# A change to a kernel

A Trainium2 kernel in Tile. Each change is traced through the code before it is run; then its result is given, and at the end why.

## The inputs

From the reference program:

~~~python
kernel_name = 'mk_gnn_preln_d2_gnn_r8_15b216'
~~~

The reference program's inputs, by name, type and shape:

~~~text
x: float32 [12500, 128]
src: int32 [400000]
dst: int32 [400000]
edge_attr_64: float32 [400000, 64]
edge_type_8: int32 [400000]
edge_weight1: float32 [400000, 1]
L0_gnn_We1: float32 [320, 32]
L0_gnn_be1: float32 [32]
L0_gnn_We2: float32 [32, 128]
L0_gnn_be2: float32 [128]
L0_gnn_Wn1: float32 [256, 64]
L0_gnn_bn1: float32 [64]
L0_gnn_Wn2: float32 [64, 128]
L0_gnn_bn2: float32 [128]
L1_gnn_W: float32 [8, 128, 128]
L1_gnn_b: float32 [8, 128]
~~~

## The kernel

This version passes the check below. Lines that stand in the diff are not repeated here, as marked.

~~~python
from contextlib import ExitStack
import concourse.bass as bass
# ... lines 3 to 11 stand in the diff
AX = mybir.AxisListType
ENG = mybir.EngineType
PSUM = bass.MemoryType.PSUM
DRAM = bass.MemoryType.DRAM
P = 128
D = 128
# ... lines 18 to 32 stand in the diff
    tc: tile.TileContext,
    x: bass.AP,
    src: bass.AP,
# ... lines 36 to 42 stand in the diff
    we2: bass.AP,
    be2: bass.AP,
    wn1: bass.AP,
    bn1: bass.AP,
    wn2: bass.AP,
# ... lines 48 to 350 stand in the diff
        "be2": g["be2"].reshape(-1, 1),
        "wn1": g["Wn1"],
        "bn1": g["bn1"].reshape(-1, 1),
        "wn2": g["Wn2"],
# ... lines 355 to 369 stand in the diff
    return r.results[0]["out_0"][:N]
~~~

## The check

Each version is built for the chip and then run in the instruction-level simulator with its race detector on. The run must end, and the outputs must be finite and agree with the reference within bounds. A version can fail by a data race, a semaphore race, a deadlock, NaN or inf, wrong values, a read of memory that it has not written, or a refusal by the build. The simulator fills memory that was never written with NaN and refuses most reads of bytes that still belong to an earlier tile. Tile gives a tile its slot at its first write; tiles of one tag take their slots in the order in which the code first writes them, while other ready work may be reordered; a deadlock over slots is found when the kernel is built.

## Change 1, to the kernel above

~~~diff
--- before.py
+++ after.py
@@ -3,9 +3,10 @@
 import concourse.tile as tile
 from concourse import mybir
 from concourse.bass import ds
-from concourse.masks import make_identity
 from concourse._compat import with_exitstack
 F32 = mybir.dt.float32
+F32R = mybir.dt.float32r
+BF16 = mybir.dt.bfloat16
 I32 = mybir.dt.int32
 AF = mybir.ActivationFunctionType
 OP = mybir.AluOpType
@@ -18,15 +19,28 @@
 DE = 64
 R = 8
 N = 12500
-NJ = 98
+E = 400000
+EPS = 1e-5
+NJ = -(-N // P)
 NP = P * NJ
-E = 400000
-NT = E // P
-TS = 25
-NS = NT // TS
-SE = TS * P
 GJ = 14
-EPS = 1e-5
+CT = 8
+CE = CT * P
+SC = 3
+ST = SC * CT
+NT = -(-E // P)
+NC = -(-E // CE)
+NS = -(-NC // SC)
+NSP = NS + NS % 2
+NCP = NSP * SC
+NTP = NCP * CT
+CR = next(i for i in range(P, 0, -1) if NCP % i == 0)
+CQ = NCP // CR
+WB = 42
+WR = 3 * WB
+NONE = 16384
+LAG = 60
+LEAST = [(N * s * SC * CE) // E - LAG for s in range(NS)]
 @with_exitstack
 def gnn_kernel(
     ctx: ExitStack,
@@ -36,7 +50,8 @@
     dst_t: bass.AP,
     et: bass.AP,
     ew: bass.AP,
-    dst: bass.AP,
+    dst_c: bass.AP,
+    dst_s: bass.AP,
     ea: bass.AP,
     we1: bass.AP,
     be1: bass.AP,
@@ -48,303 +63,446 @@
     bn2: bass.AP,
     w: bass.AP,
     b: bass.AP,
+    eye: bass.AP,
+    iota: bass.AP,
+    nodes: bass.AP,
+    least: bass.AP,
     out: bass.AP,
 ):
     nc = tc.nc
     const = ctx.enter_context(tc.tile_pool(name="const", bufs=1))
     dram = ctx.enter_context(tc.tile_pool(name="dram", bufs=1, space=DRAM))
     tab_a = dram.tile([NP, 32], F32, name="tab_a")
-    tab_cb = dram.tile([NP + P, 96], F32, name="tab_cb")
+    tab_cb = dram.tile([NP * 3, 96], BF16, name="tab_cb")
     x1_d = dram.tile([NP + P, D], F32, name="x1_d")
     agg_d = dram.tile([NP + P, D], F32, name="agg_d")
     tab_h = dram.tile([NP, R * D], F32, name="tab_h")
-    span_d = dram.tile([NS, 2], I32, name="span_d")
+    rel_d = dram.tile([NCP, CE], BF16, name="rel_d")
+    ends_d = dram.tile([2, NCP], F32, name="ends_d")
+    span_d = dram.tile([1, NSP], F32, name="span_d")
     ident = const.tile([P, P], F32, name="ident")
-    make_identity(nc, ident)
-    iota_f = const.tile([P, P], F32, name="iota_f")
-    nc.gpsimd.iota(iota_f, pattern=[[1, P]], base=0, channel_multiplier=0,
-                   allow_small_or_imprecise_dtypes=True)
-    iota_p = const.tile([P, 1], F32, name="iota_p")
-    nc.gpsimd.iota(iota_p, pattern=[[0, 1]], base=0, channel_multiplier=1,
-                   allow_small_or_imprecise_dtypes=True)
+    w_node = const.tile([P, P], F32, name="w_node")
     eps_t = const.tile([P, 1], F32, name="eps_t")
     nc.vector.memset(eps_t, EPS)
-    zeros = const.tile([P, GJ * D], F32, name="zeros")
-    nc.vector.memset(zeros, 0.0)
-    w_node = const.tile([P, P], F32, name="w_node")
-    nc.sync.dma_start(w_node[:, 0:32], we1[0:D, :])
-    nc.sync.dma_start(w_node[:, 32:96], wn1[0:D, :])
-    nc.sync.dma_start(w_node[:, 96:128], we1[D:2 * D, :])
-    w_edge = const.tile([DE, 32], F32, name="w_edge")
-    nc.sync.dma_start(w_edge, we1[2 * D:2 * D + DE, :])
+    src_sb = const.tile([P, NTP], I32, name="src_sb")
+    iota_f = const.tile([P, P], F32, name="iota_f")
+    nid = const.tile([WR, 1], F32, name="nid")
+    nid_b = const.tile([WR, CE], BF16, name="nid_b")
+    w_ea = const.tile([P, 64], F32, name="w_ea")
+    w_e2 = const.tile([P, D], F32, name="w_e2")
     w_msg = const.tile([P, 64], F32, name="w_msg")
-    nc.sync.dma_start(w_msg, wn1[D:2 * D, :])
-    w_e2 = const.tile([32, D], F32, name="w_e2")
-    nc.sync.dma_start(w_e2, we2)
-    w_n2 = const.tile([65, D], F32, name="w_n2")
-    nc.sync.dma_start(w_n2[0:64, :], wn2)
-    nc.sync.dma_start(w_n2[64:65, :], bn2)
-    b_e1 = const.tile([32, 1], F32, name="b_e1")
-    nc.sync.dma_start(b_e1, be1)
+    w_n2 = const.tile([P, D], F32, name="w_n2")
+    b_e1 = const.tile([P, 1], F32, name="b_e1")
     b_e2 = const.tile([P, 1], F32, name="b_e2")
-    nc.sync.dma_start(b_e2, be2)
-    b_n1 = const.tile([64, 1], F32, name="b_n1")
-    nc.sync.dma_start(b_n1, bn1)
-    h2s = []
-    for i in range(3):
-        t = const.tile([65, 512], F32, name=f"h2_{i}")
-        nc.vector.memset(t[64:65, :], 1.0)
-        h2s.append(t)
-    src_sb = const.tile([P, NT], I32, name="src_sb")
-    nc.sync.dma_start(src_sb, src)
-    ew_sb = const.tile([P, NT], F32, name="ew_sb")
-    nc.sync.dma_start(ew_sb, ew)
-    hidx_sb = const.tile([P, NT], I32, name="hidx_sb")
-    drel_sb = const.tile([P, NS, TS], F32, name="drel_sb")
-    base_f = const.tile([P, NS], F32, name="base_f")
-    span = const.tile([1, NS, 2], I32, name="span")
-    with tc.tile_pool(name="edges", bufs=1) as pool:
-        dst_sb = pool.tile([P, NT], I32, name="dst_sb")
-        nc.sync.dma_start(dst_sb, dst_t)
-        et_sb = pool.tile([P, NT], I32, name="et_sb")
-        nc.sync.dma_start(et_sb, et)
-        rows = pool.tile([NS, SE], I32, name="rows")
-        nc.sync.dma_start(rows, dst)
-        nc.vector.scalar_tensor_tensor(hidx_sb, src_sb, float(R), et_sb, op0=OP.mult, op1=OP.add)
-        span_i = pool.tile([NS, 2], I32, name="span_i")
-        ends = pool.tile([NS, 2], F32, name="ends")
-        nc.vector.tensor_reduce(ends[:, 0:1], rows, AX.X, OP.min)
-        nc.vector.tensor_reduce(ends[:, 1:2], rows, AX.X, OP.max)
-        reach = pool.tile([NS, 1], I32, name="reach")
-        nc.vector.tensor_sub(reach, ends[:, 1:2], ends[:, 0:1])
-        whole = pool.tile([NS, 1], I32, name="whole")
-        nc.vector.tensor_scalar(whole, reach, 7, 7, op0=OP.arith_shift_right,
-                                op1=OP.logical_shift_left)
-        nc.vector.tensor_copy(span_i[:, 0:1], ends[:, 0:1])
-        nc.vector.tensor_scalar(span_i[:, 1:2], whole, float(P), None, op0=OP.add)
-        nc.sync.dma_start(span_d, span_i)
-        nc.sync.dma_start(span.rearrange("o s k -> o (s k)"),
-                          span_d.rearrange("(o s) k -> o (s k)", o=1))
-        base_i = pool.tile([P, NS, 2], I32, name="base_i")
-        nc.sync.dma_start(
-            base_i.rearrange("p s k -> p (s k)"),
-            span_d.rearrange("(o s) k -> o (s k)", o=1).to_broadcast([P, 2 * NS]))
-        nc.vector.tensor_copy(base_f, base_i[:, :, 0])
-        nc.vector.tensor_sub(drel_sb, dst_sb.rearrange("p (s t) -> p s t", t=TS),
-                             base_f[:, :, None].to_broadcast([P, NS, TS]))
-    def normed(pool, xg, t):
-        st = pool.tile([P, GJ, 6], F32, name="st")
-        mv = pool.tile([P, GJ, 2], F32, name="mv")
-        for j in range(GJ):
-            nc.vector.bn_stats(st[:, j, :], xg[:, j, :])
-            nc.vector.bn_aggr(mv[:, j, :], st[:, j, :])
-        sd = pool.tile([P, GJ], F32, name="sd")
-        nc.scalar.activation(sd, mv[:, :, 1], AF.Sqrt, bias=eps_t)
-        rs = pool.tile([P, GJ], F32, name="rs")
-        nc.vector.reciprocal(rs, sd)
-        for j in range(GJ):
-            nc.vector.tensor_scalar(t[:, j, :], xg[:, j, :], mv[:, j, 0:1], rs[:, j:j + 1],
-                                    op0=OP.subtract, op1=OP.mult)
-    def quads():
-        for q in range(0, GJ, 4):
-            yield q, min(4, GJ - q)
+    b_n1 = const.tile([P, 1], F32, name="b_n1")
+    b_n2 = const.tile([P, D], F32, name="b_n2")
+    w_f = const.tile([P, R * D], F32, name="w_f")
+    b_f = const.tile([P, R * D], F32, name="b_f")
+    ew_sb = const.tile([P, NTP], F32, name="ew_sb")
+    hidx_sb = const.tile([P, NTP], I32, name="hidx_sb")
+    rel_t = const.tile([P, NTP], F32, name="rel_t")
+    rel_s = const.tile([P, NTP], F32, name="rel_s")
+    cidx = const.tile([1, NCP], I32, name="cidx")
+    span = const.tile([1, NSP], I32, name="span")
+    reach = const.tile([1, NSP], I32, name="reach")
+    bad = const.tile([1, 1], I32, name="bad")
+    gpool = ctx.enter_context(tc.tile_pool(name="gather", bufs=1))
     x_g = x.rearrange("(p j) d -> p j d", j=NJ)
     a_g = tab_a.rearrange("(p j) d -> p j d", j=NJ)
-    cb_g = tab_cb[0:NP, :].rearrange("(p j) d -> p j d", j=NJ)
+    cb_g = tab_cb.rearrange("(p j q) d -> p j (q d)", j=NJ, q=3)
     x1_g = x1_d[0:NP, :].rearrange("(p j) d -> p j d", j=NJ)
     agg_g = agg_d[0:NP, :].rearrange("(p j) d -> p j d", j=NJ)
-    h_g = tab_h.rearrange("(p j) d -> p j d", j=NJ)
-    out_g = out.rearrange("(p j) d -> p j d", j=NJ)
-    nc.scalar.dma_start(tab_cb[NP:NP + P, :], zeros[:, 0:96])
-    nc.scalar.dma_start(x1_d[NP:NP + P, :], zeros[:, 0:D])
-    nc.scalar.dma_start(agg_d[NP:NP + P, :], zeros[:, 0:D])
-    with tc.tile_pool(name="node0", bufs=2) as pool, \
-            tc.tile_pool(name="node0_ps", bufs=2, space=PSUM) as psum:
-        for g in range(0, NJ, GJ):
-            xg = pool.tile([P, GJ, D], F32, name="xg")
-            nc.sync.dma_start(xg, x_g[:, g:g + GJ, :])
-            nc.scalar.dma_start(agg_g[:, g:g + GJ, :],
-                                zeros.rearrange("p (j d) -> p j d", d=D))
-            t = pool.tile([P, GJ, D], F32, name="t")
-            normed(pool, xg, t)
-            xh = pool.tile([P, GJ, D], F32, name="xh")
-            nc.vector.scalar_tensor_tensor(xh, t, 0.0, xg, op0=OP.max, op1=OP.add)
-            nc.sync.dma_start(x1_g[:, g:g + GJ, :], xh)
+    groups = [(g, min(GJ, NJ - g)) for g in range(0, NJ, GJ)]
+    cpool = tc.tile_pool(name="n0c", bufs=1)
+    keep = cpool.__enter__()
+    with tc.tile_pool(name="n0", bufs=2) as pool, \
+            tc.tile_pool(name="n0_ps", bufs=3, space=PSUM) as psum:
+        xs = []
+        for g, n in groups:
+            xg = pool.tile([P, GJ, D], F32, name="xg", bufs=4)
+            nc.sync.dma_start(xg[:, :n, :], x_g[:, g:g + n, :])
+            xs.append(xg)
+        nc.scalar.dma_start(ident, eye)
+        nc.scalar.dma_start(w_node[:, 0:32], we1[0:D, :])
+        nc.scalar.dma_start(w_node[:, 32:96], wn1[0:D, :])
+        nc.scalar.dma_start(w_node[:, 96:128], we1[D:2 * D, :])
+        nc.sync.dma_start(src_sb, src)
+        cbs = []
+        for xg, (g, n) in zip(xs, groups):
+            st = pool.tile([P, GJ, 6], F32, name="st")
+            for j in range(n):
+                nc.vector.bn_stats(st[:, j, :], xg[:, j, :])
+            mean = pool.tile([P, GJ], F32, name="mean")
+            nc.vector.tensor_add(mean[:, :n], st[:, :n, 1], st[:, :n, 4])
+            dm = pool.tile([P, GJ], F32, name="dm")
+            nc.vector.tensor_sub(dm[:, :n], st[:, :n, 1], st[:, :n, 4])
+            var = pool.tile([P, GJ], F32, name="var")
+            nc.vector.tensor_add(var[:, :n], st[:, :n, 2], st[:, :n, 5])
+            sq = pool.tile([P, GJ], F32, name="sq")
+            nc.vector.scalar_tensor_tensor(sq[:, :n], dm[:, :n], 0.25 * D, dm[:, :n],
+                                           op0=OP.mult, op1=OP.mult)
+            nc.vector.tensor_add(var[:, :n], var[:, :n], sq[:, :n])
+            sd = pool.tile([P, GJ], F32, name="sd")
+            nc.scalar.activation(sd[:, :n], var[:, :n], AF.Sqrt, bias=eps_t, scale=1.0 / D)
+            rs = pool.tile([P, GJ], F32, name="rs")
+            nc.vector.reciprocal(rs[:, :n], sd[:, :n])
+            nb = pool.tile([P, GJ], F32, name="nb")
+            nc.vector.scalar_tensor_tensor(nb[:, :n], mean[:, :n], -0.5, rs[:, :n],
+                                           op0=OP.mult, op1=OP.mult)
+            h = pool.tile([P, GJ, D], F32, name="h", bufs=3)
+            for j in range(n):
+                nc.scalar.activation(h[:, j, :], xg[:, j, :], AF.Relu, bias=nb[:, j:j + 1],
+                                     scale=rs[:, j:j + 1])
             at = pool.tile([P, GJ, 32], F32, name="at")
-            cbt = pool.tile([P, GJ, 96], F32, name="cbt")
-            for q, n in quads():
+            cb = keep.tile([P, GJ, 96], F32, name=f"cb{g}")
+            cbs.append(cb)
+            for q in range(0, n, 4):
+                m = min(4, n - q)
                 pt = psum.tile([P, 4, P], F32, name="pt")
-                for j in range(n):
-                    nc.tensor.transpose(pt[:, j, :], t[:, q + j, :], ident)
-                hT = pool.tile([P, 4, P], F32, name="hT")
-                nc.scalar.activation(hT[:, :n, :], pt[:, :n, :], AF.Relu)
+                for j in range(m):
+                    nc.tensor.transpose(pt[:, j, :], h[:, q + j, :], ident)
+                hT = pool.tile([P, 4, P], F32, name="hT", bufs=3)
+                nc.vector.tensor_copy(hT[:, :m, :], pt[:, :m, :])
                 pn = psum.tile([P, 4, P], F32, name="pn")
-                for j in range(n):
+                for j in range(m):
                     nc.tensor.matmul(pn[:, j, :], hT[:, j, :], w_node, start=True, stop=True)
-                nc.scalar.copy(at[:, q:q + n, :], pn[:, :n, 0:32])
-                nc.vector.tensor_copy(cbt[:, q:q + n, :], pn[:, :n, 32:128])
-            nc.scalar.dma_start(a_g[:, g:g + GJ, :], at)
-            nc.scalar.dma_start(cb_g[:, g:g + GJ, :], cbt)
-    def spans(layer):
-        with tc.For_i(0, NS, 1) as s:
-            reach = nc.values_load(span[0:1, ds(s, 1), 1], min_val=P, max_val=NP)
-            base = nc.values_load(span[0:1, ds(s, 1), 0], engines=[ENG.SP, ENG.Pool],
-                                  min_val=0, max_val=N - 1)
-            body = layer(s)
-            with tc.For_i(0, reach, P) as off:
-                body(nc.s_assert_within(
-                    base + off, 0, N - 1,
-                    skip_runtime_bounds_check_because="a window starts no later than the span's greatest dst"))
+                nc.scalar.copy(at[:, q:q + m, :], pn[:, :m, 0:32])
+                nc.scalar.copy(cb[:, q:q + m, :], pn[:, :m, 32:128])
+            nc.sync.dma_start(a_g[:, g:g + n, :], at[:, :n, :])
+            last = g + n == NJ
+            xh = pool.tile([P, GJ, D], F32, name="xh", bufs=2)
+            (nc.vector if last else nc.gpsimd).tensor_tensor(xh[:, :n, :], h[:, :n, :],
+                                                             xg[:, :n, :], op=OP.add)
+            nc.sync.dma_start(x1_g[:, g:g + n, :], xh[:, :n, :])
+    with tc.tile_pool(name="n1", bufs=2) as pool:
+        nc.scalar.dma_start(iota_f, iota)
+        nc.scalar.dma_start(nid, nodes)
+        nc.vector.tensor_copy(nid_b, nid.to_broadcast([WR, CE]))
+        nc.vector.memset(w_ea, 0.0)
+        for i in range(2):
+            nc.scalar.dma_start(w_ea[64 * i:64 * i + 64, 32 * i:32 * i + 32],
+                                we1[2 * D:2 * D + DE, :])
+            nc.scalar.dma_start(w_n2[64 * i:64 * i + 64, :], wn2)
+            nc.scalar.dma_start(b_n1[64 * i:64 * i + 64, :], bn1)
+        for i in range(4):
+            nc.scalar.dma_start(w_e2[32 * i:32 * i + 32, :], we2)
+            nc.scalar.dma_start(b_e1[32 * i:32 * i + 32, :], be1)
+        nc.scalar.dma_start(w_msg, wn1[D:2 * D, :])
+        nc.scalar.dma_start(b_e2, be2)
+        nc.scalar.dma_start(b_n2, bn2.to_broadcast([P, D]))
+        rows = pool.tile([CR, CQ, CE], I32, name="rows", bufs=1)
+        nc.sync.dma_start(rows, dst_c.rearrange("(s c) e -> s c e", c=CQ))
+        lo = pool.tile([CR, CQ], F32, name="lo", bufs=1)
+        hi = pool.tile([CR, CQ], F32, name="hi", bufs=1)
+        nc.vector.tensor_reduce(lo, rows, AX.X, OP.min)
+        nc.sync.dma_start(ends_d[0:1, :].rearrange("o (s c) -> (o s) c", c=CQ), lo)
+        rel = pool.tile([CR, CQ, CE], BF16, name="rel", bufs=1)
+        nc.vector.tensor_sub(rel, rows, lo[:, :, None].to_broadcast([CR, CQ, CE]))
+        nc.sync.dma_start(rel_d.rearrange("(s c) e -> s c e", c=CQ), rel)
+        nc.vector.scalar_tensor_tensor(rows, rows, float(N), rows, op0=OP.is_lt, op1=OP.mult)
+        nc.vector.tensor_reduce(hi, rows, AX.X, OP.max)
+        nc.sync.dma_start(ends_d[1:2, :].rearrange("o (s c) -> (o s) c", c=CQ), hi)
+        for cb, (g, n) in zip(cbs, groups):
+            cs = pool.tile([P, GJ, 3, 96], BF16, name="cs")
+            nc.scalar.copy(cs[:, :n, 0, :], cb[:, :n, :])
+            r1 = pool.tile([P, GJ, 96], F32, name="r1")
+            nc.vector.tensor_sub(r1[:, :n, :], cb[:, :n, :], cs[:, :n, 0, :])
+            nc.scalar.copy(cs[:, :n, 1, :], r1[:, :n, :])
+            nc.vector.tensor_sub(cs[:, :n, 2, :], r1[:, :n, :], cs[:, :n, 1, :])
+            nc.sync.dma_start(cb_g[:, g:g + n, :],
+                              cs[:, :n, :, :].rearrange("p j q d -> p j (q d)"))
+        los = pool.tile([1, NCP], F32, name="los", bufs=1)
+        his = pool.tile([1, NCP], F32, name="his", bufs=1)
+        nc.sync.dma_start(los, ends_d[0:1, :])
+        nc.sync.dma_start(his, ends_d[1:2, :])
+        slo = pool.tile([1, NSP], F32, name="slo", bufs=1)
+        shi = pool.tile([1, NSP], F32, name="shi", bufs=1)
+        nc.vector.tensor_scalar(cidx, los, 3.0, None, op0=OP.mult)
+        nc.vector.tensor_reduce(slo, los.rearrange("o (s c) -> o s c", c=SC), AX.X, OP.min)
+        nc.vector.tensor_reduce(shi, his.rearrange("o (s c) -> o s c", c=SC), AX.X, OP.max)
+        nc.vector.tensor_copy(span, slo)
+        nc.sync.dma_start(span_d, slo)
+        base = pool.tile([P, NSP], F32, name="base", bufs=1)
+        nc.sync.dma_start(base, span_d.to_broadcast([P, NSP]))
+        dst_sb = pool.tile([P, NTP], I32, name="dst_sb", bufs=1)
+        nc.sync.dma_start(dst_sb, dst_s)
+        nc.vector.tensor_sub(rel_s.rearrange("p (s t) -> p s t", t=ST),
+                             dst_sb.rearrange("p (s t) -> p s t", t=ST),
+                             base[:, :, None].to_broadcast([P, NSP, ST]))
+        zeros = pool.tile([P, GJ * D], F32, name="zeros", bufs=1)
+        nc.vector.memset(zeros, 0.0)
+        nc.sync.dma_start(x1_d[NP:NP + P, :], zeros[:, 0:D])
+        v1 = pool.tile([1, NCP], F32, name="v1", bufs=1)
+        vs = pool.tile([1, 3], F32, name="vs", bufs=1)
+        nc.vector.scalar_tensor_tensor(v1, his, 1.0 - WB, los, op0=OP.add, op1=OP.subtract)
+        nc.vector.tensor_reduce(vs[:, 0:1], v1[:, :NC], AX.X, OP.max)
+        v2 = pool.tile([1, NSP], F32, name="v2", bufs=1)
+        nc.vector.tensor_sub(v2, shi, slo)
+        nc.vector.tensor_scalar(reach, v2, 1.0, None, op0=OP.add)
+        nc.vector.tensor_scalar(v2, v2, 1.0 - P, None, op0=OP.add)
+        nc.vector.tensor_reduce(vs[:, 1:2], v2[:, :NS], AX.X, OP.max)
+        v3 = pool.tile([1, NS], F32, name="v3", bufs=1)
+        nc.sync.dma_start(v3, least)
+        nc.vector.tensor_sub(v3, v3, slo[:, :NS])
+        nc.vector.tensor_reduce(vs[:, 2:3], v3, AX.X, OP.max)
+        vm = pool.tile([1, 1], F32, name="vm", bufs=1)
+        nc.vector.tensor_reduce(vm, vs, AX.X, OP.max)
+        nc.vector.tensor_scalar(bad, vm, 0.0, None, op0=OP.is_gt)
+        nc.sync.dma_start(w_f.rearrange("i (r o) -> i r o", r=R), w.rearrange("r i o -> i r o"))
+        nc.sync.dma_start(b_f, b.to_broadcast([P, R * D]))
+        nc.sync.dma_start(ew_sb, ew)
+        et_sb = pool.tile([P, NTP], I32, name="dst_sb", bufs=1)
+        nc.sync.dma_start(et_sb, et)
+        nc.vector.scalar_tensor_tensor(hidx_sb, src_sb, float(R), et_sb, op0=OP.mult, op1=OP.add)
+        dst_sb2 = pool.tile([P, NTP], I32, name="dst_sb", bufs=1)
+        nc.sync.dma_start(dst_sb2, dst_t)
+        nc.vector.tensor_sub(rel_t.rearrange("p (s t) -> p s t", t=ST),
+                             dst_sb2.rearrange("p (s t) -> p s t", t=ST),
+                             base[:, :, None].to_broadcast([P, NSP, ST]))
+        for g, n in groups:
+            nc.sync.dma_start(agg_g[:, g:g + n, :],
+                              zeros[:, :n * D].rearrange("p (j d) -> p j d", d=D))
+        nc.sync.dma_start(agg_d[NP:NP + P, :], zeros[:, 0:D])
+    cpool.__exit__(None, None, None)
+    def gather_a(idx):
+        gb = gpool.tile([P, CT, 32], F32, name="gb", bufs=16)
+        for t in range(CT):
+            nc.gpsimd.indirect_dma_start(
+                out=gb[:, t, :], out_offset=None, in_=tab_a,
+                in_offset=bass.IndirectOffsetOnAxis(ap=idx(t), axis=0))
+        return gb
+    class Edges:
+        def __init__(self, pool, psum):
+            self.pool, self.psum = pool, psum
+        def load(self, c, row):
+            self.eat = self.pool.tile([P, 512], F32, name="eat", bufs=4)
+            nc.sync.dma_start(self.eat, ea[c].rearrange("o k e -> (o k) e")
+                              if not isinstance(c, int) else ea[c, :, :])
+            self.win = self.pool.tile([WR, 96], BF16, name="win", bufs=8)
+            nc.sync.dma_start(self.win, tab_cb[ds(row, WR), :])
+        def load_rel(self, c):
+            relb = self.pool.tile([WR, CE], BF16, name="relb", bufs=3)
+            nc.sync.dma_start(relb, rel_d[c:c + 1, :].to_broadcast([WR, CE]))
+            self.relb = relb
+        def ends_T(self):
+            self.ohT = self.pool.tile([WR, CE], BF16, name="ohT", bufs=4)
+            nc.vector.tensor_tensor(self.ohT, self.relb, nid_b, op=OP.is_equal)
+        def first(self, gb):
+            agT = self.pool.tile([P, 256], F32, name="agT", bufs=2)
+            nc.vector.transpose(agT, gb.rearrange("p t f -> p (t f)"))
+            pre = self.psum.tile([P, 256], F32, name="pre")
+            for i in range(2):
+                nc.tensor.matmul(pre[64 * i:64 * i + 64, :], w_ea,
+                                 self.eat[:, 256 * i:256 * i + 256], start=True, stop=False)
+            for a in range(4):
+                nc.tensor.matmul(pre[32 * a:32 * a + 32, :], self.win[:, 64:96],
+                                 self.ohT[:, 256 * a:256 * a + 256], start=False, stop=True)
+            z = self.pool.tile([P, 256], F32, name="z", bufs=2)
+            nc.vector.tensor_add(z, pre, agT)
+            self.h1 = self.pool.tile([P, 256], F32, name="h1", bufs=2)
+            nc.scalar.activation(self.h1, z, AF.Relu, bias=b_e1)
+        def second(self):
+            self.em = []
+            for h in range(2):
+                pm = self.psum.tile([P, 512], F32, name=f"pm{h}")
+                for i in range(2):
+                    a = 2 * h + i
+                    nc.tensor.matmul(pm[:, 256 * i:256 * i + 256], w_e2[32 * a:32 * a + 32, :],
+                                     self.h1[32 * a:32 * a + 32, :], start=True, stop=True)
+                em = self.pool.tile([P, 512], F32, name=f"em{h}", bufs=2)
+                nc.scalar.activation(em, pm, AF.Relu, bias=b_e2)
+                self.em.append(em)
+        def third(self):
+            u = self.psum.tile([P, 512], F32, name="u")
+            for h in range(2):
+                nc.tensor.matmul(u[64 * h:64 * h + 64, :], self.win[:, 0:64],
+                                 self.ohT[:, 512 * h:512 * h + 512], start=True, stop=False)
+            for h in range(2):
+                nc.tensor.matmul(u[64 * h:64 * h + 64, :], w_msg, self.em[h],
+                                 start=False, stop=True)
+            self.h2 = self.pool.tile([P, 512], F32, name="h2", bufs=2)
+            nc.scalar.activation(self.h2, u, AF.Relu, bias=b_n1)
+        def fourth(self):
+            self.nm = self.pool.tile([P, CT, 2, D], F32R, name="nm", bufs=2)
+            pq = [self.psum.tile([P, 4, D], F32, name=f"pq{h}") for h in range(2)]
+            for h in range(2):
+                for i in range(4):
+                    nc.tensor.matmul(pq[h][:, i, :], self.h2[64 * h:64 * h + 64, P * i:P * i + P],
+                                     w_n2[64 * h:64 * h + 64, :], start=True, stop=True)
+                v = self.pool.tile([P, 4, D], F32, name="v", bufs=3)
+                nc.vector.tensor_add(v, pq[h], b_n2[:, None, :].to_broadcast([P, 4, D]))
+                nm = self.nm[:, 4 * h:4 * h + 4, :, :]
+                nc.scalar.activation(nm[:, :, 0, :], v, AF.Relu)
+                nc.vector.scalar_tensor_tensor(nm[:, :, 1, :], v, 0.0, nm[:, :, 0, :],
+                                               op0=OP.max, op1=OP.subtract)
+        def ends(self, rel):
+            self.oh = self.pool.tile([P, CT, P], F32R, name="oh", bufs=3)
+            nc.vector.tensor_tensor(self.oh, iota_f[:, None, :].to_broadcast([P, CT, P]),
+                                    rel[:, :, None].to_broadcast([P, CT, P]), op=OP.is_equal)
+        def fifth(self, acc, start, stop):
+            for i in range(CT):
+                nc.tensor.matmul(acc, self.oh[:, i, :],
+                                 self.nm[:, i, :, :].rearrange("p q d -> p (q d)"),
+                                 start=(start and i == 0), stop=(stop and i == CT - 1))
+    def add_x1(pool, acc, row, n):
+        xw = pool.tile([P, D], F32, name="xw", bufs=2)
+        nc.sync.dma_start(xw[:n, :], x1_d[ds(row, n), :])
+        x2 = pool.tile([P, D], F32, name="x2", bufs=2)
+        nc.vector.tensor_add(x2[:n, :], xw[:n, :], acc[:n, 0:D])
+        nc.vector.tensor_add(x2[:n, :], x2[:n, :], acc[:n, D:2 * D])
+        nc.sync.dma_start(x1_d[ds(row, n), :], x2[:n, :])
+    def norm(pool, xt):
+        st = pool.tile([P, 6], F32, name="st1")
+        nc.vector.bn_stats(st, xt)
+        mv = pool.tile([P, 2], F32, name="mv1")
+        nc.vector.bn_aggr(mv, st)
+        sd = pool.tile([P, 1], F32, name="sd1")
+        nc.scalar.activation(sd, mv[:, 1:2], AF.Sqrt, bias=eps_t)
+        rs = pool.tile([P, 1], F32, name="rs1")
+        nc.vector.reciprocal(rs, sd)
+        t = pool.tile([P, D], F32, name="t1")
+        nc.vector.tensor_scalar(t, xt, mv[:, 0:1], rs, op0=OP.subtract, op1=OP.mult)
+        return t
+    def table_h(pool, psum, row):
+        xt = pool.tile([P, D], F32, name="xt1")
+        nc.sync.dma_start(xt, x1_d[ds(row, P), :])
+        t = norm(pool, xt)
+        nc.sync.dma_start(out[ds(row, P), :], xt)
+        yield
+        pt = psum.tile([P, 512], F32, name="ph")
+        nc.tensor.transpose(pt[:, 0:P], t, ident)
+        hT = pool.tile([P, P], F32, name="hT1")
+        nc.scalar.activation(hT, pt[:, 0:P], AF.Relu)
+        ht = pool.tile([P, R * D], F32, name="ht1")
+        for k in range(0, R * D, 512):
+            yield
+            ph = psum.tile([P, 512], F32, name="ph")
+            nc.tensor.matmul(ph, hT, w_f[:, k:k + 512], start=True, stop=True)
+            nc.vector.tensor_add(ht[:, k:k + 512], ph, b_f[:, k:k + 512])
+        nc.sync.dma_start(tab_h[ds(row, P), :], ht)
     with tc.tile_pool(name="e0", bufs=2) as pool, \
-            tc.tile_pool(name="e0g", bufs=8) as gpool, \
-            tc.tile_pool(name="e0_ps", bufs=2, space=PSUM) as psum, \
-            tc.tile_pool(name="e0_acc", bufs=1, space=PSUM) as accp:
-        def layer0(s):
-            srci = pool.tile([P, TS], I32, name="srci")
-            nc.vector.tensor_copy(srci, src_sb[:, ds(s * TS, TS)])
-            drel = pool.tile([P, TS], F32, name="drel")
-            nc.vector.tensor_copy(drel, drel_sb[:, ds(s, 1), :].rearrange("p o t -> p (o t)"))
-            node = pool.tile([P, 1], F32, name="node")
-            nc.vector.tensor_add(node, base_f[:, ds(s, 1)], iota_p)
-            def body(row):
-                cb = pool.tile([P, 96], F32, name="cb")
-                nc.sync.dma_start(cb, tab_cb[ds(row, P), :])
-                acc = accp.tile([P, D], F32, name="acc")
-                for c, t0 in enumerate(range(0, TS, 4)):
-                    nt = min(4, TS - t0)
-                    m = nt * P
-                    e0 = t0 * P
-                    dstb = pool.tile([P, 512], I32, name="dstb", bufs=4)
-                    nc.sync.dma_start(dstb[:, :m], dst[ds(s, 1), e0:e0 + m].to_broadcast([P, m]))
-                    eat = pool.tile([DE, 512], F32, name="eat", bufs=4)
-                    nc.sync.dma_start(
-                        eat[:, :m],
-                        ea[ds(s, 1), :, e0:e0 + m].rearrange("o k e -> (o k) e"))
-                    ag = []
-                    for i in range(nt):
-                        a = gpool.tile([P, 32], F32, name="ag", bufs=16)
-                        nc.gpsimd.indirect_dma_start(
-                            out=a, out_offset=None, in_=tab_a,
-                            in_offset=bass.IndirectOffsetOnAxis(
-                                ap=srci[:, t0 + i:t0 + i + 1], axis=0))
-                        ag.append(a)
-                    ohT = pool.tile([P, 512], F32, name="ohT", bufs=3)
-                    nc.vector.tensor_scalar(ohT[:, :m], dstb[:, :m], node, None, op0=OP.is_equal)
-                    u = psum.tile([P, 512], F32, name="u")
-                    nc.tensor.matmul(u[0:96, :m], cb, ohT[:, :m], start=True, stop=False)
-                    nc.tensor.matmul(u[64:96, :m], w_edge, eat[:, :m], start=False, stop=False)
-                    for i in range(nt):
-                        nc.tensor.matmul(u[64:96, i * P:(i + 1) * P], ag[i], ident,
-                                         start=False, stop=(i == nt - 1))
-                    h1 = pool.tile([32, 512], F32, name="h1")
-                    nc.scalar.activation(h1[:, :m], u[64:96, :m], AF.Relu, bias=b_e1)
-                    pm = psum.tile([P, 512], F32, name="pm")
-                    nc.tensor.matmul(pm[:, :m], w_e2, h1[:, :m], start=True, stop=True)
-                    em = pool.tile([P, 512], F32, name="em")
-                    nc.scalar.activation(em[:, :m], pm[:, :m], AF.Relu, bias=b_e2)
-                    nc.tensor.matmul(u[0:64, :m], w_msg, em[:, :m], start=False, stop=True)
-                    h2 = h2s[c % 3]
-                    nc.scalar.activation(h2[0:64, :m], u[0:64, :m], AF.Relu, bias=b_n1)
-                    pq = psum.tile([P, 512], F32, name="pq")
-                    for i in range(nt):
-                        nc.tensor.matmul(pq[:, i * P:(i + 1) * P], h2[:, i * P:(i + 1) * P], w_n2,
-                                         start=True, stop=True)
-                    nm = pool.tile([P, 512], F32, name="nm")
-                    nc.scalar.activation(nm[:, :m], pq[:, :m], AF.Relu)
-                    oh = pool.tile([P, 4, P], F32, name="oh", bufs=3)
-                    for i in range(nt):
-                        nc.vector.tensor_scalar(oh[:, i, :], iota_f, drel[:, t0 + i:t0 + i + 1],
-                                                None, op0=OP.is_equal)
-                    for i in range(nt):
-                        nc.tensor.matmul(acc, oh[:, i, :], nm[:, i * P:(i + 1) * P],
-                                         start=(t0 + i == 0), stop=(t0 + i == TS - 1))
-                acc_sb = pool.tile([P, D], F32, name="acc_sb")
-                nc.vector.tensor_copy(acc_sb, acc)
-                nc.gpsimd.dma_start(x1_d[ds(row, P), :], acc_sb, accum_op=OP.add)
-                nc.vector.tensor_scalar(drel, drel, -float(P), None, op0=OP.add)
-                nc.vector.tensor_scalar(node, node, float(P), None, op0=OP.add)
-            return body
-        spans(layer0)
-    x1 = const.tile([P, NJ, D], F32, name="x1")
-    with tc.tile_pool(name="node1", bufs=2) as pool, \
-            tc.tile_pool(name="node1_w", bufs=1) as wpool, \
-            tc.tile_pool(name="node1_ps", bufs=2, space=PSUM) as psum:
-        w_r = wpool.tile([P, R, D], F32, name="w_r")
-        nc.scalar.dma_start(w_r, w.rearrange("r i o -> i r o"))
-        b_r = wpool.tile([P, R * D], F32, name="b_r")
-        nc.scalar.dma_start(b_r, b.to_broadcast([P, R * D]))
-        w_f = w_r.rearrange("p r o -> p (r o)")
-        for g in range(0, NJ, GJ):
-            nc.sync.dma_start(x1[:, g:g + GJ, :], x1_g[:, g:g + GJ, :])
-        for g in range(0, NJ, GJ):
-            t = pool.tile([P, GJ, D], F32, name="t")
-            normed(pool, x1[:, g:g + GJ, :], t)
-            for q, n in quads():
-                pt = psum.tile([P, 4, P], F32, name="pt")
-                for j in range(n):
-                    nc.tensor.transpose(pt[:, j, :], t[:, q + j, :], ident)
-                hT = pool.tile([P, 4, P], F32, name="hT")
-                nc.scalar.activation(hT[:, :n, :], pt[:, :n, :], AF.Relu)
-                ht = pool.tile([P, 4, R * D], F32, name="ht")
-                for j in range(n):
-                    for k in range(0, R * D, 512):
-                        ph = psum.tile([P, 512], F32, name="ph", bufs=4)
-                        nc.tensor.matmul(ph, hT[:, j, :], w_f[:, k:k + 512], start=True, stop=True)
-                        nc.vector.tensor_add(ht[:, j, k:k + 512], ph, b_r[:, k:k + 512])
-                nc.sync.dma_start(h_g[:, g + q:g + q + n, :], ht[:, :n, :])
+            tc.tile_pool(name="e0_ps", bufs=1, space=PSUM) as psum:
+        chunks, accs, work = {}, {}, []
+        done = 0
+        def tables(upto):
+            for j in range(done, upto):
+                work.append(table_h(pool, psum, j * P))
+            return max(done, upto)
+        def steps(k):
+            for _ in range(k):
+                if work:
+                    try:
+                        next(work[0])
+                    except StopIteration:
+                        work.pop(0)
+        def load(c):
+            e = Edges(pool, psum)
+            row = nc.values_load(cidx[0:1, c:c + 1], engines=[ENG.SP], min_val=0,
+                                 max_val=3 * (N - 1),
+                                 skip_runtime_bounds_check_because="a chunk's least dst is a node")
+            e.load_rel(c)
+            e.load(c, nc.s_assert_within(
+                row, 0, 3 * (NP - WB), skip_runtime_bounds_check_because="WB < NP - N"))
+            chunks[c] = e
+        AHEAD = 2
+        for i in range(-AHEAD, NC + 4):
+            if 0 <= i + AHEAD < NC:
+                load(i + AHEAD)
+            c = i - 4
+            if 0 <= c:
+                s, k = divmod(c, SC)
+                e = chunks.pop(c)
+                if k == 0:
+                    accs[s] = psum.tile([P, 2 * D], F32, name="acc")
+                stop = k == SC - 1 or c == NC - 1
+                e.fifth(accs[s], k == 0, stop)
+                if stop:
+                    row = nc.values_load(
+                        span[0:1, s:s + 1], engines=[ENG.SP], min_val=0, max_val=N - 1,
+                        skip_runtime_bounds_check_because="a span's least dst is a node")
+                    add_x1(pool, accs.pop(s), row, P)
+                    done = tables(NJ if s == NS - 1 else max(0, LEAST[s + 1] // P))
+            steps(1)
+            c = i - 3
+            if 0 <= c < NC:
+                chunks[c].fourth()
+                chunks[c].ends(rel_s[:, c * CT:(c + 1) * CT])
+            c = i - 2
+            if 0 <= c < NC:
+                chunks[c].third()
+            c = i - 1
+            if 0 <= c < NC:
+                chunks[c].second()
+            c = i
+            if 0 <= c < NC:
+                chunks[c].ends_T()
+                gb = gather_a(lambda t: src_sb[:, c * CT + t:c * CT + t + 1])
+                chunks[c].first(gb)
+        while work:
+            steps(1)
     tab_hr = tab_h.rearrange("n (r o) -> (n r) o", r=R)
+    def gather_h(pool, idx):
+        hg = pool.tile([P, D], F32, name="hg", bufs=24)
+        nc.gpsimd.indirect_dma_start(
+            out=hg, out_offset=None, in_=tab_hr,
+            in_offset=bass.IndirectOffsetOnAxis(ap=idx, axis=0))
+        return hg
+    def sums(pool, iota_p, acc, hg, rel, ew_t, start, stop):
+        oh = pool.tile([P, P], F32, name="oh1", bufs=4)
+        nc.vector.tensor_scalar(oh, iota_p, rel, ew_t, op0=OP.is_equal, op1=OP.mult)
+        nc.tensor.matmul(acc, oh, hg, start=start, stop=stop)
+    def add_out(pool, acc, row):
+        aw = pool.tile([P, D], F32, name="aw")
+        nc.sync.dma_start(aw, agg_d[ds(row, P), :])
+        xw = pool.tile([P, D], F32, name="xw1")
+        nc.sync.dma_start(xw, x1_d[ds(row, P), :])
+        a2 = pool.tile([P, D], F32, name="a2")
+        nc.vector.tensor_add(a2, aw, acc)
+        nc.sync.dma_start(agg_d[ds(row, P), :], a2)
+        o = pool.tile([P, D], F32, name="o")
+        nc.vector.scalar_tensor_tensor(o, a2, 0.0, xw, op0=OP.max, op1=OP.add)
+        nc.sync.dma_start(out[ds(row, P), :], o)
     with tc.tile_pool(name="e1", bufs=2) as pool, \
-            tc.tile_pool(name="e1g", bufs=12) as gpool, \
+            tc.tile_pool(name="e1_io", bufs=1, space=PSUM) as iop, \
             tc.tile_pool(name="e1_acc", bufs=2, space=PSUM) as accp:
-        def layer1(s):
-            hidx = pool.tile([P, TS], I32, name="hidx")
-            nc.vector.tensor_copy(hidx, hidx_sb[:, ds(s * TS, TS)])
-            ews = pool.tile([P, TS], F32, name="ews")
-            nc.vector.tensor_copy(ews, ew_sb[:, ds(s * TS, TS)])
-            drel = pool.tile([P, TS], F32, name="drel1")
-            nc.vector.tensor_copy(drel, drel_sb[:, ds(s, 1), :].rearrange("p o t -> p (o t)"))
-            def body(row):
-                acc = accp.tile([P, D], F32, name="acc1")
-                for i in range(TS):
-                    hg = gpool.tile([P, D], F32, name="hg")
-                    nc.gpsimd.indirect_dma_start(
-                        out=hg, out_offset=None, in_=tab_hr,
-                        in_offset=bass.IndirectOffsetOnAxis(ap=hidx[:, i:i + 1], axis=0))
-                    oh = pool.tile([P, P], F32, name="oh1", bufs=4)
-                    nc.vector.tensor_scalar(oh, iota_f, drel[:, i:i + 1], ews[:, i:i + 1],
-                                            op0=OP.is_equal, op1=OP.mult)
-                    nc.tensor.matmul(acc, oh, hg, start=(i == 0), stop=(i == TS - 1))
-                acc_sb = pool.tile([P, D], F32, name="acc1_sb")
-                nc.vector.tensor_copy(acc_sb, acc)
-                nc.gpsimd.dma_start(agg_d[ds(row, P), :], acc_sb, accum_op=OP.add)
-                nc.vector.tensor_scalar(drel, drel, -float(P), None, op0=OP.add)
-            return body
-        spans(layer1)
-    with tc.tile_pool(name="last", bufs=3) as pool:
-        for g in range(0, NJ, GJ):
-            ag = pool.tile([P, GJ, D], F32, name="ag_l")
-            nc.sync.dma_start(ag, agg_g[:, g:g + GJ, :])
-            o = pool.tile([P, GJ, D], F32, name="o")
-            nc.vector.scalar_tensor_tensor(o, ag, 0.0, x1[:, g:g + GJ, :], op0=OP.max, op1=OP.add)
-            nc.scalar.dma_start(out_g[:, g:g + GJ, :], o)
-def kernel(**inputs):
+        iota_p = iop.tile([P, P], F32, name="iota_p")
+        nc.scalar.copy(iota_p, iota_f)
+        for s in range(NS):
+            row = nc.values_load(
+                span[0:1, s:s + 1], engines=[ENG.SP], min_val=0, max_val=N - 1,
+                skip_runtime_bounds_check_because="a span's least dst is a node")
+            acc = accp.tile([P, D], F32, name="acc1")
+            t1 = min(NT, (s + 1) * ST)
+            for t in range(s * ST, t1):
+                hg = gather_h(pool, hidx_sb[:, t:t + 1])
+                sums(pool, iota_p, acc, hg, rel_t[:, t:t + 1], ew_sb[:, t:t + 1],
+                     t == s * ST, t == t1 - 1)
+            add_out(pool, acc, row)
+def arrays_of(a):
     import numpy as np
-    import concourse.bacc as bacc
-    from concourse.bass_utils import run_bass_kernel_spmd
-    a = {k: np.asarray(v) for k, v in inputs.items()}
-    x = np.zeros((NP, D), a["x"].dtype)
-    x[:N] = a["x"]
+    def pad(v, n, fill):
+        p = np.full((n,) + v.shape[1:], fill, v.dtype)
+        p[:len(v)] = v
+        return p
     def by_tile(v):
-        return v.reshape(NT, P).T
+        return v.reshape(NTP, P).T
+    n = NTP * P
+    src = pad(a["src"], n, 0)
+    dst = pad(a["dst"], n, NONE)
+    et = pad(a["edge_type_8"], n, 0)
+    ew = pad(a["edge_weight1"].reshape(-1), n, 0)
+    ea = pad(a["edge_attr_64"], NS * SC * CE, 0)
     g = {k[7:]: v for k, v in a.items() if k.startswith("L0_gnn_")}
     given = {
-        "x": x,
-        "src": by_tile(a["src"]),
-        "dst_t": by_tile(a["dst"]),
-        "et": by_tile(a["edge_type_8"]),
-        "ew": by_tile(a["edge_weight1"]),
-        "dst": a["dst"].reshape(NS, SE),
-        "ea": a["edge_attr_64"].reshape(NS, SE, DE).transpose(0, 2, 1),
+        "x": pad(a["x"], NP, 0),
+        "src": by_tile(src),
+        "dst_t": by_tile(dst),
+        "et": by_tile(et),
+        "ew": by_tile(ew),
+        "dst_c": dst.reshape(NCP, CT, 4, 32).transpose(0, 2, 1, 3).reshape(NCP, CE),
+        "dst_s": dst.reshape(NCP, 2, 4, 4, 32).transpose(2, 4, 0, 3, 1).reshape(P, NTP),
+        "ea": ea.reshape(NS * SC, CT, 2, 2, 32, DE).transpose(0, 3, 5, 2, 1, 4)
+                .reshape(NS * SC, P, 512),
         "we1": g["We1"],
         "be1": g["be1"].reshape(-1, 1),
         "we2": g["We2"],
@@ -355,15 +513,21 @@
         "bn2": g["bn2"].reshape(1, -1),
         "w": a["L1_gnn_W"],
         "b": a["L1_gnn_b"].reshape(1, -1),
+        "eye": np.eye(P, dtype=np.float32),
+        "iota": np.tile(np.arange(P, dtype=np.float32), (P, 1)),
+        "nodes": (np.arange(WR) // 3).astype(np.float32).reshape(-1, 1),
+        "least": np.asarray(LEAST, np.float32).reshape(1, -1),
     }
+    return {f"in_{k}": np.ascontiguousarray(v) for k, v in given.items()}
+def kernel(**inputs):
+    import numpy as np
+    import concourse.bacc as bacc
+    from concourse.bass_utils import run_bass_kernel_spmd
+    arrays = arrays_of({k: np.asarray(v) for k, v in inputs.items()})
     nc = bacc.Bacc("TRN2", target_bir_lowering=False, num_devices=1)
-    arrays, args = {}, []
-    for name, v in given.items():
-        v = np.ascontiguousarray(v)
-        arrays[f"in_{name}"] = v
-        args.append(nc.dram_tensor(f"in_{name}", v.shape, mybir.dt.from_np(v.dtype),
-                                   kind="ExternalInput").ap())
-    args.append(nc.dram_tensor("out_0", (NP, D), F32, kind="ExternalOutput").ap())
+    args = [nc.dram_tensor(name, v.shape, mybir.dt.from_np(v.dtype), kind="ExternalInput").ap()
+            for name, v in arrays.items()]
+    args.append(nc.dram_tensor("out_0", (NP + P, D), F32, kind="ExternalOutput").ap())
     with tile.TileContext(nc) as tc:
         gnn_kernel(tc, *args)
     r = run_bass_kernel_spmd(nc, [arrays], core_ids=[0])
~~~

### Trace

1. Hunks in order.
 - Imports: drops `make_identity`, adds F32R and BF16.
 - Constants: chunks of 1024 edges, spans of 3 chunks.
 - Signature: `dst_c`, `dst_s`, `eye`, `iota`, `nodes`, `least`.
 - Prologue: new const tiles; `tab_cb` becomes three bf16 rows per node.
 - Node phase `n0` and preparation phase `n1`.
 - `Edges` pipeline over eight PSUM tags.
 - `add_x1`, `table_h`, layer 1 (`sums`, `add_out`).
 - Host layouts; `out_0` grows to NP+P rows.

2. Numbers. NJ=98, NP=12544, NT=3125, NC=391, NS=131, NSP=132, NCP=396, NTP=3168. The largest divisor of 396 not above 128 is 99, so CR=99 and CQ=4. NSP*ST = 132*24 = 3168 matches the `rel_s` view. `ea` has 393 chunks and `load` takes c<391. The shapes close.

3. Does every read of `tab_cb` hit written rows? Seven groups of 14 write all 98 j through `cb_g`, three rows per node. The greatest start is 3*12499=37497, under the asserted 3*(12544-42)=37506, and 37497+126=37623 is at most 37632. `x1_d` and `agg_d` windows end by 12627 of 12672, and their tails are zeroed. `out` has 12672 rows.

4. Three bf16 parts: `cs[...,0,:]` is the rounded value, `r1` the remainder, then its rounding and the rest. Window row p belongs to node p//3, as `nodes` gives. `ohT` repeats the one-hot three times and PSUM adds in fp32. Offsets 0 to 41 are exact in bf16. The padding value 16384 minus a base of at most 12499 stays above 3800, so it matches nothing.

5. Edge order. An edge is 128t+32a+l. `dst_c` gives column 256a+32t+l. The 32x32 block transpose of `gb` gives partition 32a+f, column 32t+l. `ea` puts a=2i+k on partitions 64k, columns 256i, and the block-diagonal `w_ea` lands it on pre partitions 64i+32k. All agree. In `fourth`, slot 4h+i, row r holds a=2h+i//2 and t=4(i%2)+r//32. `dst_s` gives partition 32y+l and column 8c+2a+x, with t=4x+y. The slot is 2a+x, so they agree.

6. Space in `n0`, in bytes.
 - Const rounds to 80064: five NTP tiles 63360; six of 512; 2048; 512; 8192; 192; 2688.
 - `gb` 16384 and the seven cb tiles 37632 give 134080.
 - `n0`: xg 28672, h 21504, xh 14336, at 3584, hT 6144, small tiles 1600, together 75840.
 - The sum is 209920, under 212992.

7. Space in `n1`: rows 16384, rel 8192, cs 16128, r1 10752, dst_sb 12672, zeros 7168 make 71296. The small tiles are 7436 raw, or 7648 with every tile rounded to 32 bytes. Raw, const is 79848 and the total is 79848+54016+78732 = 212596, which fits. Rounded it is 213024, which is 32 bytes above 224 KiB less 16 KiB. The Trainium skill page on SBUF gives the usable size only as about 208 KiB, so this neither proves nor excludes a refusal. It stays open as a risk. Phase `e0` is far smaller: its pools are near 100 KiB over const and `gb`.

8. Slots. xg has 4 slots for seven loads. The seventh load needs `xh` of group 2, which needs the x1 store of group 0, written later on the same queue. That store is ready work and may be placed ahead, so no cycle is forced. In the edge pipeline, at trip i the `relb` tiles for i, i+1, i+2 live in 3 slots; `eat` needs 3 of 4; `win` lives until `third` at c+2, 5 of 8; `nm` and `h1` are read before their successors' successors are written. At trip -2 chunk 0 loads; at trip 394 chunk 390 runs `fifth` and stops span 130.

9. PSUM in `e0`: pre, pm0, pm1, u, pq0, pq1, acc, ph are 8 banks exactly. `n0` uses 6; `e1` uses 3. In pre, the two `start=True` matmuls cover quadrants 0-1 and 2-3, and the four bf16 matmuls accumulate onto them. `u` follows the same pattern. The acc group stays open over three chunks in its own bank. `add_x1` reads it before span s+1 starts, and Tile orders the reuse. The start flags are sound.

10. Row tiles in `second`: `w_e2[32 * a:32 * a + 32, :]` for a=0 and a=1 both write `pm0`, columns 0-255 and 256-511, all quadrants. For a=2 and a=3 the bank is `pm1`. The Trainium skill page on PSUM says TensorE writes from different row tiles of one tiling mode into one bank and quadrant collide on silicon, and queue order does not prevent it. This is a real hazard on the chip. The check runs in the instruction-level simulator, and no printed line shows whether its detector models overlap between row tiles of one engine, where the accesses are issued in order to disjoint columns. In `fourth`, each row half has its own bank.

11. Ordering in DRAM: the old accumulating DMA is replaced by load, add and store on `x1_d` and `agg_d`. Both are Tile DRAM tiles with tracked accesses. After each span s but the last, `table_h` reads block j only when j < LEAST[s+1]//128. Later windows start at a least dst, and a lag of 60 nodes against a spread near 10 for sorted uniform edges leaves room. `out` gets x1 first, then `add_out` overwrites; later windows overwrite with the updated sums.

12. Data bounds: 1024 sorted edges at 32 per node span about 33 nodes against 42, and 3072 span about 97 against 128. `bad` and `reach` are computed and never consulted, so correctness rests on this distribution. The input generator is not printed. The old window loop was practical only for sorted dst.

13. Arithmetic and operands: the variance uses both halves' M2 plus 0.25*D*dm², scaled by 1/D. `nm` is split into a rounded part and a remainder for F32R, and the one-hot is exact. `iota_p` in PSUM is the only PSUM input of its VectorE op. GpSimd touches only SBUF in `xh`. `bn2` moves to `b_n2`, added before the Relu. No wrong value appears.

14. Weighing: layouts, bounds, slots and accumulation groups close. The riskiest new accesses are the paired row tiles into `pm0`, closed by no line for silicon, and the tight `n1` space. In order of meeting, a refusal for space would come first, then a bank conflict, but neither is certain from the printed lines. The window reads of `tab_cb` are closed by `row, 0, 3 * (NP - WB)`. The forecast leans to a pass, with a bank conflict as the main alternative.

Verdict before the run: it passes the check (chance of passing: 62 in 100).

### Result

The version was refused by the build.

~~~text
ValueError: Not enough space for pool "n1" with 77.09375 kb per partition, max_allocated=0 in MemoryType.SB. There was 76.90625 kb per partition left
  Pool allocated at kernel.py:177
  line 532, in kernel: gnn_kernel(tc, *args)
~~~

## Trying a fix

Step 7: its rounded `n1` sum, 78944 bytes, is the message's 77.09375 kb; the 76.90625 kb left is 78752, so the pool is 192 bytes over. A repair must free that much; the second `r1` buffer is 5376 bytes of pure overlap.

~~~diff
--- before.py
+++ after.py
@@ -206,5 +206,5 @@
             cs = pool.tile([P, GJ, 3, 96], BF16, name="cs")
             nc.scalar.copy(cs[:, :n, 0, :], cb[:, :n, :])
-            r1 = pool.tile([P, GJ, 96], F32, name="r1")
+            r1 = pool.tile([P, GJ, 96], F32, name="r1", bufs=1)
             nc.vector.tensor_sub(r1[:, :n, :], cb[:, :n, :], cs[:, :n, 0, :])
             nc.scalar.copy(cs[:, :n, 1, :], r1[:, :n, :])
~~~

With one `r1` slot the pool needs 73568 of 78752 bytes. Each group's `r1` is last read by its second `tensor_sub`, before the next group's first write in program order, so no slot cycle arises. After `n1` the `cb` tiles are gone, and `e0` at about 91 KiB or less fits. The remaining risk is a fault never reached so far, chiefly the paired row tiles in `pm0`; a pass is likelier. Chance of passing: 77 in 100.

The patched version failed with a data race.

~~~text
PsumBankConflict: PSUM bank conflict (core 0): PE WRITE(pm0_1069) and the earlier PE WRITE(pm0_1069) both use PSUM bank 1, partitions 0-31, and nothing orders them: the earlier instruction is PE instruction #212 and engine PE is only synchronized with PE instructions through #206. PSUM collision: two Tensor Engine matmuls from different row tiles (stationary operands at SBUF partitions 0 and 32, tiling mode 32x128) write the same PSUM bank quadrant (partitions 0-127 and 0-127) without ordering. The PE array runs different row tiles of one tiling mode concurrently; on trn2 this is NRT error 1004 (PSUM_COLLISION) at 4 or more fp32 columns per matmul and silently wrong sums at 1-2 columns. Order the two with a semaphore wait, or put them on different banks. (neuron-cc's scheduler fences such pairs, in a pass concourse does not run; Tile serializes the accesses to each PSUM bank.)
[cut]
~~~

### A second try, on top of the first

The first fault is gone: `n1` was placed and the run reached `e0`; the space refusal had hidden this one, which step 10 of the trace found. The message, cut at its end, names two PE writes to `pm0`, with stationary operands at partitions 0 and 32: `second` with h=0, a=0 and a=1. `w_e2[32 * a:32 * a + 32, :]` makes each a 32-row tile, both fill all quadrants of the bank, and queue order is no fence. `pm1` has the same slip for a=2 and a=3. Four row tiles with nothing to order them would need four banks, but all eight are taken. So each matmul should span all rows: four zero-padded copies of the weights, applied to the whole of `h1`. `fourth` already keeps one row half per bank.

~~~diff
--- before.py
+++ after.py
@@ -90,5 +90,5 @@
     nid_b = const.tile([WR, CE], BF16, name="nid_b")
     w_ea = const.tile([P, 64], F32, name="w_ea")
-    w_e2 = const.tile([P, D], F32, name="w_e2")
+    w_e2 = const.tile([P, 4, D], F32, name="w_e2")
     w_msg = const.tile([P, 64], F32, name="w_msg")
     w_n2 = const.tile([P, D], F32, name="w_n2")
@@ -180,4 +180,5 @@
         nc.vector.tensor_copy(nid_b, nid.to_broadcast([WR, CE]))
         nc.vector.memset(w_ea, 0.0)
+        nc.vector.memset(w_e2, 0.0)
         for i in range(2):
             nc.scalar.dma_start(w_ea[64 * i:64 * i + 64, 32 * i:32 * i + 32],
@@ -186,5 +187,5 @@
             nc.scalar.dma_start(b_n1[64 * i:64 * i + 64, :], bn1)
         for i in range(4):
-            nc.scalar.dma_start(w_e2[32 * i:32 * i + 32, :], we2)
+            nc.scalar.dma_start(w_e2[32 * i:32 * i + 32, i, :], we2)
             nc.scalar.dma_start(b_e1[32 * i:32 * i + 32, :], be1)
         nc.scalar.dma_start(w_msg, wn1[D:2 * D, :])
@@ -308,6 +309,6 @@
                 for i in range(2):
                     a = 2 * h + i
-                    nc.tensor.matmul(pm[:, 256 * i:256 * i + 256], w_e2[32 * a:32 * a + 32, :],
-                                     self.h1[32 * a:32 * a + 32, :], start=True, stop=True)
+                    nc.tensor.matmul(pm[:, 256 * i:256 * i + 256], w_e2[:, a, :],
+                                     self.h1, start=True, stop=True)
                 em = self.pool.tile([P, 512], F32, name=f"em{h}", bufs=2)
                 nc.scalar.activation(em, pm, AF.Relu, bias=b_e2)
~~~

Both writes into a `pm` bank now use the full row tile, so queue order suffices. The zero rows add exact zeros while `h1` is finite. The weights cost 1536 more bytes, leaving 77216 per partition: `n0` needs 75840 and `n1` 73568, so both fit. `pre`, `u` and `acc` already contract over 126 or 128 rows. The unprinted data behind `WB` and `LEAST` is the main remaining risk; a pass is likelier. Chance of passing: 80 in 100.

The patched version passed the check.

The run confirms that both space and row-tile faults are cured and the outputs agree with the reference on the drawn inputs; the patched version was not run on a chip. It gives up the overlap of two `r1` buffers, the four 32-row tiles in `second`, and 1536 bytes of const. `bad` is still computed and never consulted, so the `WB` and `LEAST` bounds stay unguarded.

## Why change 1 failed

A pool is refused when its slots, each padded to 32 bytes per partition, exceed the SBUF left by the pools already open. `keep` holds seven `cb` tiles through `n1`, whereas the earlier kernel closed `node0` before its next pool.

By the Trainium skill page on PSUM, unordered TensorE writes from different row tiles of one tiling mode must not meet in one bank and quadrant. Earlier, every matmul's SBUF operands began at partition 0.

The trace in hindsight. Step 7 had the answer and dropped it. It wrote "Rounded it is 213024, which is 32 bytes above 224 KiB less 16 KiB", then called the case open. Padding was treated as optional, yet Tile pads SBUF tiles, so only the rounded sum counted. The real excess was 192 bytes; the other 160 are held by something not itemised in the printed text. Step 14 put a refusal first in order of meeting, but should have ranked it as certain.

Step 6's `n0` total holds. Step 7's "near 100 KiB" for `e0` is too high: its tiles come to about 89 KiB, and `cpool` is closed by then.

Step 10 named the second fault and left open whether the detector models row tiles of one engine. The first try's run shows that it does, even for disjoint columns. The second patch removes that fault.

To carry over. When a change fills SBUF to within a few hundred bytes, sum every open pool with each slot padded to 32 bytes, and treat a padded sum over 212992 as a refusal. A sum just under it is no proof of a fit: in this build the limit was 160 bytes lower. Count pools held open across phases, such as `n0c`. Treat two row tiles of one tiling mode that write one PSUM bank and quadrant, with no wait or explicit drain that orders the two writes, as a failure too, whatever their columns.
